# A change to a kernel

A Trainium2 kernel in raw Bass. Each change is traced through the code before it is run; then its result is given, and at the end why.

## The inputs

From the reference program:

~~~python
kernel_name = 'mk_hybrid_d1_jaxref_r8_7d6f32'
~~~

The reference program's inputs, by name, type and shape:

~~~text
L0_attn_a_x: float32 [8, 512, 128]
L0_attn_a_gamma: float32 [128]
L0_attn_a_beta: float32 [128]
L0_attn_a_W_in: float32 [128, 512]
L0_attn_a_W_conv: float32 [256, 4]
L0_attn_a_b_conv: float32 [256]
L0_attn_a_W_x: float32 [256, 40]
L0_attn_a_W_dt: float32 [8, 256]
L0_attn_a_b_dt: float32 [256]
L0_attn_a_A_log: float32 [256, 16]
L0_attn_a_Dskip: float32 [256]
L0_attn_a_W_out: float32 [256, 128]
L0_attn_b_W1: float32 [128, 512]
L0_attn_b_b1: float32 [512]
L0_attn_b_W2: float32 [128, 512]
L0_attn_b_b2: float32 [512]
L0_attn_b_Wz: float32 [512, 512]
L0_attn_b_bz: float32 [512]
L0_attn_b_Wh: float32 [512, 512]
L0_attn_b_bh: float32 [512]
L0_attn_b_Wo: float32 [512, 128]
L0_attn_b_bo: float32 [128]
L0_ffn_w_up: float32 [512, 128]
L0_ffn_w_down: float32 [128, 512]
~~~

## The kernel

This version passes the check below. Parts that the changes do not touch are left out, as marked.

~~~python
from contextlib import ExitStack
import concourse.bass as bass
from concourse import mybir
F32 = mybir.dt.float32
F32R = mybir.dt.float32r
ALU = mybir.AluOpType
ACT = mybir.ActivationFunctionType
AX_X = mybir.AxisListType.X
P = 128
ROWS, SEQ, D = 8, 512, 128
TILES = SEQ // P
INNER = 256
HALVES = INNER // P
STATE = 16
TAPS = 4
RANK = 8
FF = 512
# ... lines 18 to 35 stand in the diff
        return [p for p in BANKS[WORK_BANK[product]] if LAG[p[0]] <= r < LAG[p[0]] + ROWS]
    if isinstance(i, int):
        return sum(len(there(r)) for r in range(i)) + there(i).index(product) + 1
    every = there(FIRST_FULL)
    before = sum(len(there(r)) for r in range(FIRST_FULL))
    return (i - FIRST_FULL) * len(every) + before + every.index(product) + 1
def build(nc, x, gamma, beta, W_in, W_conv, b_conv, W_x, W_dt, b_dt, A_log, Dskip, W_out,
          W1, b1, W2, b2, Wz, bz, Wh, bh, Wo, bo, w_up, w_down, out):
    ctx = ExitStack()
    with ctx:
        def sb(name, shape, dt=F32):
            return ctx.enter_context(nc.sbuf_tensor(name, shape, dt))
        def sem(name):
            return ctx.enter_context(nc.semaphore(name))
        def flat(a):
            return a.rearrange("p a b -> p (a b)")
        ident = sb("ident", [P, P])
# ... lines 53 to 61 left out
        win_hi, win_lo = sb("win_hi", [P, 2 * INNER], F32R), sb("win_lo", [P, 2 * INNER], F32R)
# ... lines 63 to 65 left out
        wout_sb = sb("wout_sb", [P, HALVES, D])
# ... lines 67 to 70 left out
        b1_c, b2_c, bz_c, bh_c = (sb(n, [P, FB]) for n in ("b1_c", "b2_c", "bz_c", "bh_c"))
# ... lines 72 to 83 left out
        base_tok = sb("base_tok", [P, TILES, D])
        h_hi, h_lo = sb("h_hi", [P, SEQ], F32R), sb("h_lo", [P, SEQ], F32R)
# ... lines 86 to 89 left out
        dtu = sb("dtu", [P, HALVES, SEQ])
        b_all = sb("b_all", [P, 2, SEQ])
        inflow = sb("inflow", [P, 2, HALVES, SEQ])
        state = sb("state", [P, 3, HALVES, SEQ])
        sp_relu = dtu
        conv = sp_abs = state[:, 2, :, :]
        skip_u = inflow[:, 1, :, :]
        gated = inflow[:, 0, :, :]
        gated_tok = z_tok
        x1_tok, x2_tok, x2b_tok = (sb(n, [P, TILES, D]) for n in ("x1_tok", "x2_tok", "x2b_tok"))
        x3_tok = sb("x3_tok", [P, TILES, D])
        out_tok = x3_tok
        NORMS = (1, 2, 3)
        stat = {m: sb("stat%d" % m, [P, TILES, 6]) for m in NORMS}
        mv = {m: sb("mv%d" % m, [P, TILES, 2]) for m in NORMS}
        vv = {m: sb("vv%d" % m, [P, 2, TILES]) for m in NORMS}
# ... lines 106 to 120 stand in the diff
        rscale = {c: sb("rscale_" + c, [P, TILES]) for c in "ac"}
        in_f = act_b
        in_hi, in_lo = sb("in_hi", [P, FB, SEQ], F32R), sb("in_lo", [P, FB, SEQ], F32R)
# ... lines 124 to 136 stand in the diff
        b_ps, c_ps = pb("b_ps", [P, SEQ]), pb("c_ps", [P, SEQ])
        y_ps = [pb("y_ps0", [P, SEQ]), pb("y_ps1", [P, SEQ])]
        work = [pb("work0", [P, SEQ]), pb("work1", [P, SEQ])]
# ... lines 140 to 142 left out
        s_passed = sem("passed")
# ... lines 144 to 155 left out
        s_ht, s_hhi, s_hlo = sem("h_transposed"), sem("h_hi_ready"), sem("h_lo_ready")
        s_xi, s_z, s_ztok = sem("xi_full"), sem("z_full"), sem("z_tok_ready")
        s_conv, s_u, s_skip, s_y0 = sem("conv_steps"), sem("u_ready"), sem("skip_ready"), sem("y_started")
        s_xdbl, s_xdhi, s_xdlo = sem("xdbl_full"), sem("xd_hi_ready"), sem("xd_lo_ready")
        s_dtp, s_sparg, s_spexp, s_spln = (sem("dt_full"), sem("softplus_args"), sem("softplus_exp"),
                                           sem("softplus_ln"))
        s_dt, s_dtu, s_zero = sem("dt_ready"), sem("dtu_ready"), sem("zero_ready")
        s_bps, s_cps, s_ball = sem("b_full"), sem("c_full"), sem("b_copied")
        s_dA, s_inflow, s_scan, s_read, s_acc = (sem("decay_ready"), sem("inflow_ready"), sem("scan_done"),
                                                 sem("read_ready"), sem("acc_done"))
        s_gtok, s_gt, s_gated = sem("gated_tok_ready"), sem("gated_transposed"), sem("gated_ready")
        s_mix, s_x1 = sem("mix_full"), sem("x1_ready")
        s_full = [sem("work_full0"), sem("work_full1")]
        s_evac = [sem("work_evac0"), sem("work_evac1")]
# ... lines 170 to 175 left out
        s_inlo, s_keep, s_gate1, s_hid, s_mixed, s_x2b = (sem("in_lo_ready"), sem("keep_ready"), sem("gate1_ready"),
                                                          sem("hid_ready"), sem("mixed_ready"), sem("x2b_ready"))
        def wait(eng, s, value):
            if not (isinstance(value, int) and value == 0):
                eng.wait_ge(s, value)
        def full(eng, i, p):
            wait(eng, s_full[WORK_BANK[p]], mark(i, p))
        def evacuated(eng, i, p):
            wait(eng, s_evac[WORK_BANK[p]], mark(i, p))
        def bank_free(eng, i, p):
            wait(eng, s_evac[WORK_BANK[p]], mark(i, p) - 1)
        def work_of(p):
            return work[WORK_BANK[p]]
        def made(p):
            return s_full[WORK_BANK[p]], 1
        def emptied(p):
# ... lines 192 to 215 stand in the diff
        block = ctx.enter_context(nc.Block())
        W_MIX, W_TAIL = 16 * (9 + 2 + 4), 16 * (9 + TILES)
        @block.sync
        def _(sp):
            def load_x(b):
                wait(sp, s_htok, b)
                wait(sp, s_base, b)
# ... lines 223 to 269 left out
        def _(pool):
# ... lines 271 to 279 left out
            def prepare(i, s):
# ... lines 281 to 290 left out
            def mix_root(b):
                pool.wait_ge(s_mvv, b + 1)
                pool.tensor_tensor(flat(m_root[:, :, :]), flat(m_vv[:, :, :]), minus_half[:, :], ALU.pow
                                   ).then_inc(s_mroot, 1)
            def mix_base(b):
                pool.wait_ge(s_mgs, 2 * b + 2)
                wait(pool, s_x1, b)
                pool.sem_inc(s_passed)
                for j in range(TILES):
                    last = pool.tensor_scalar(base_tok[:, j, :], x_tok[:, j, :], m_gain[:, j:j + 1],
                                              m_shift[:, j:j + 1], ALU.mult, ALU.add)
                last.then_inc(s_base, 1)
            def mix_h_lo(b):
# ... lines 304 to 339 stand in the diff
                pool.tensor_tensor(flat(root[m][:, :, :]), flat(vv[m][:, :, :]),
                                   (minus_half if m == 2 else plus_half)[:, :], ALU.pow).then_inc(s_root[m], 1)
            def ffn_sumsq(t, c):
                sq = square[c]
                pool.wait_ge(s_sq[c], FB * t + 4)
                pool.tensor_tensor(sq[:, 0:2, :], sq[:, 0:2, :], sq[:, 2:4, :], ALU.add).then_inc(s_sq2[c], 1)
                pool.wait_ge(s_sq2[c], t + 1)
                pool.tensor_tensor(sq_sum[c], sq[:, 0, :], sq[:, 1, :], ALU.add).then_inc(s_sqsum[c], 1)
            def ffn_rms(i, c):
# ... lines 349 to 368 stand in the diff
                    evacuated(pool, i, "b.out")
                pool.tensor_tensor(x2b_tok[:, :, :], x2_tok[:, :, :], bo_tok[:, :, :], ALU.add).then_inc(s_x2b, 1)
# ... lines 371 to 400 stand in the diff
                if (i, s) == (0, SCAN + 1):
                    act.wait_ge(s_w_tail, W_TAIL)
                    act.activation(w12_hi[:, :], w12_f, ACT.Copy).then_inc(s_hi12, 1)
                    act.wait_ge(s_w_zh, 32)
                if i == 0 and s in (SCAN + 3, SCAN + 5, SCAN + 7, SCAN + 9):
                    k = (s - SCAN - 3) // 2
                    act.activation(wzh_hi[:, k, :], wzh_f[:, k, :], ACT.Copy).then_inc(s_hizh, 1)
                if (i, s) == (0, SCAN + 11):
                    act.wait_ge(s_tern_t, 1)
                    act.activation(up_t[:, :], work[0][:, :], ACT.Copy).then_inc(s_tern, 1)
                    act.wait_ge(s_tern_t, 2)
                    act.activation(flat(down_t[:, :, :]), work[1][:, :], ACT.Copy).then_inc(s_tern, 1)
            def mix_h(b):
                act.wait_ge(s_ht, b + 1)
                act.activation(h_f, b_ps[:, :], ACT.Identity, bias=beta_c[:, 0:1], scale=gamma_c[:, 0:1])
# ... lines 416 to 422 stand in the diff
                act.activation(u[:, h, :], conv[:, h, :], ACT.Silu).then_inc(s_u, 1)
            def mix_xd(b):
                act.wait_ge(s_xdbl, b + 1)
                act.activation(xd[:, :], b_ps[:, :], ACT.Copy).then_inc(s_xdhi, 1)
            def mix_softplus(b):
                for h in range(HALVES):
                    act.wait_ge(s_dtp, HALVES * b + h + 1)
# ... lines 430 to 441 left out
            def mix_decay(b, n):
                if n == 0:
                    act.wait_ge(s_dt, b + 1)
                    act.wait_ge(s_zero, b + 1)
                else:
                    act.wait_ge(s_scan, STATE * b + n)
                act.activation(dA[:, 0, :], dt[:, 0, :], ACT.Exp, scale=decay_c[:, 0, n:n + 1])
                act.activation(dA[:, 1, 1:SEQ], dt[:, 1, 1:SEQ], ACT.Exp, scale=decay_c[:, 1, n:n + 1]
# ... lines 450 to 467 stand in the diff
                    mix_decay(b, 0)
                if 0 <= n < STATE - 1:
# ... lines 470 to 475 left out
            def norm_hi(i, m):
                p = {1: "a.norm1", 2: "a.norm2", 3: "b.norm3"}[m]
                full(act, i, p)
                act.activation(n_hi[m][:, :], work_of(p)[:, :], ACT.Copy).then_inc(s_nhi[m], 1)
            def ffn_gelu(i, c, j):
                p = c + ".up%d" % j
                full(act, i, p)
                act.activation(gelu[c][:, j, :], work_of(p)[:, :], ACT.Gelu).then_inc(*emptied(p))
            def ffn_square(i, c, j):
# ... lines 485 to 491 stand in the diff
                    act.activation(in_hi[:, j, :], work_of(p)[:, :], ACT.Silu, bias=b1_c[:, j:j + 1]
                                   ).then_inc(*emptied(p))
                else:
                    act.activation(skip_f[:, j - FB, :], work_of(p)[:, :], ACT.Silu, bias=b2_c[:, j - FB:j - FB + 1]
                                   ).then_inc(*emptied(p))
            def gru_gate(i, j):
                p = "b.z%d" % j
                full(act, i, p)
                if j >= 2:
# ... lines 501 to 534 stand in the diff
                dve.wait_ge(s_eye, 2)
                dve.tensor_tensor(pick[:, :], ident[:, 0:2 * STATE], ident[:, 2 * STATE:4 * STATE], ALU.add
                                  ).then_inc(s_pick, 1)
                dve.wait_ge(s_w_mix, W_MIX)
                dve.tensor_copy(win_hi[:, :], win_f).then_inc(s_win_hi, 1)
                dve.tensor_copy(wdt_hi[:, :], wdt_f[:, :]).then_inc(s_wdt_hi, 1)
                dve.wait_ge(s_win_hi, 1)
                dve.tensor_tensor(win_lo[:, :], win_f, win_hi[:, :].bitcast(F32), ALU.subtract).then_inc(s_win, 1)
# ... lines 543 to 547 left out
            def prepare(i, s):
# ... lines 549 to 568 left out
            def mix_norm(b):
# ... lines 570 to 582 left out
            def mix_apply(b):
                dve.wait_ge(s_mroot, b + 1)
                wait(dve, s_base, b)
                dve.tensor_scalar(m_gain[:, :], m_root[:, 0, :], 1.0, None, ALU.add).then_inc(s_mgs, 1)
                dve.scalar_tensor_tensor(m_shift[:, :], m_mv[:, :, 0], -1.0, m_root[:, 0, :], ALU.mult, ALU.mult
                                         ).then_inc(s_mgs, 1)
                wait(dve, s_hlo, b)
                for j in range(TILES):
                    last = dve.tensor_scalar(h_tok[:, j, :], x_tok[:, j, :], m_mv[:, j, 0:1], m_root[:, 1, j:j + 1],
# ... lines 592 to 598 stand in the diff
                        if s == 0:
                            dve.wait_ge(s_xi, HALVES * b + h + 1)
                            dve.tensor_scalar(conv[:, h, :], dA[:, h, :], w, b_conv_c[:, h:h + 1], ALU.mult, ALU.add
                                              ).then_inc(s_conv, 1)
                        else:
                            dve.wait_ge(s_conv, HALVES * TAPS * b + HALVES * (s - 1) + h + 1)
                            dve.scalar_tensor_tensor(conv[:, h, s:SEQ], dA[:, h, 0:SEQ - s], w, conv[:, h, s:SEQ],
                                                     ALU.mult, ALU.add).then_inc(s_conv, 1)
            def mix_skip(b):
                dve.wait_ge(s_u, HALVES * b + HALVES)
                for h in range(HALVES):
                    last = dve.tensor_scalar(skip_u[:, h, :], u[:, h, :], skip_c[:, h:h + 1], None, ALU.mult)
                last.then_inc(s_skip, 1)
            def mix_xd_lo(b):
                dve.wait_ge(s_xdhi, b + 1)
                for q in (32, 96):
                    last = dve.tensor_tensor(xd[q:q + 32, :], b_ps[q:q + 32, :], xd[q:q + 32, :].bitcast(F32),
                                             ALU.subtract)
                last.then_inc(s_xdlo, 1)
# ... lines 618 to 623 stand in the diff
                if n >= 3:
                    dve.wait_ge(s_acc, STATE * b + n - 2)
                dve.tensor_tensor_scan(flat(state[:, n % 3, :, :]), flat(dA[:, :, :]), flat(inflow[:, n % 2, :, :]),
                                       0.0, ALU.mult, ALU.add).then_inc(s_scan, 1)
            def mix_read(b, n):
                dve.wait_ge(s_scan, STATE * b + n + 1)
                dve.wait_ge(s_cps, STATE * b + n + 1)
# ... lines 631 to 633 left out
            def mix_gate(b):
                dve.wait_ge(s_acc, STATE * b + STATE)
                dve.wait_ge(s_ztok, 2 * b + 2)
                for i in range(2):
                    at = flat(z_tok[:, 2 * i:2 * i + 2, :])
                    dve.tensor_tensor(at, y_ps[i][:, :], at, ALU.mult).then_inc(s_gtok, 1)
# ... lines 640 to 667 stand in the diff
                    last = dve.bn_stats(stat[m][:, j, :], src[:, j, :])
                last.then_inc(s_stat[m], 1)
                dve.wait_ge(s_stat[m], t + 1)
                dve.sem_inc(s_passed)
# ... lines 672 to 678 left out
            def norm_apply(t, m, src):
                dve.wait_ge(s_root[m], t + 1)
                by = root[m][:, 0, :]
                if m != 2:
                    dve.scalar_tensor_tensor(den[m][:, :], root[m][:, 1, :], RMS_EPS, root[m][:, 0, :],
                                             ALU.mult, ALU.add).then_inc(s_den[m], 1)
                    dve.wait_ge(s_den[m], t + 1)
                    dve.reciprocal(scale[m][:, :], den[m][:, :]).then_inc(s_scale[m], 1)
# ... lines 687 to 693 stand in the diff
                p = {1: "a.norm1", 2: "a.norm2", 3: "b.norm3"}[m]
                dve.wait_ge(s_nhi[m], t + 1)
                dve.tensor_tensor(n_lo[m][:, :], work_of(p)[:, :], n_hi[m][:, :].bitcast(F32), ALU.subtract
# ... lines 697 to 713 left out
                last.then_inc(*emptied(p))
            def gru_new(i, t, j):
# ... lines 716 to 733 stand in the diff
                dve.wait_ge(s_x2b, t + 1)
                dve.wait_ge(s_out, 16 * t + 16)
                dve.tensor_tensor(flat(x3_tok[:, :, :]), work_of("b.out")[:, :], flat(x2b_tok[:, :, :]), ALU.add
                                  ).then_inc(*emptied("b.out"))
            def a(i, t, s):
# ... lines 739 to 779 stand in the diff
                pe.matmul(dst, w_hi, r_hi, start=start, stop=False)
                pe.matmul(dst, w_lo, r_hi, start=False, stop=False)
                return pe.matmul(dst, w_hi, r_lo, start=False, stop=stop)
            def prepare(i, s):
# ... lines 784 to 796 left out
                if (i, s) == (0, SLOTS - 1):
                    pe.wait_ge(s_tern, 2)
                    pe.wait_ge(s_lo12, 1)
# ... lines 800 to 823 stand in the diff
                    last = pe.matmul(b_ps[:, :], wx_rep[:, h, :], u[:, h, :], start=(h == 0), stop=(h == HALVES - 1))
                last.then_inc(s_xdbl, 1)
            def mix_dtp(b):
                pe.wait_ge(s_xdlo, b + 1)
                for h in range(HALVES):
                    pe.matmul(dA[:, h, :], wdt_hi[:, cols(h)], xd[:, :], start=True, stop=False)
                    pe.matmul(dA[:, h, :], wdt_lo[:, cols(h)], xd[:, :], start=False, stop=True).then_inc(s_dtp, 1)
            def y_region(j, h):
                at = (j % 2) * INNER + h * P
                return y_ps[j // 2][:, at:at + P]
            def mix_skip(b):
                pe.wait_ge(s_skip, b + 1)
                pe.wait_ge(s_ztok, 2 * b + 2)
                for j in range(TILES):
                    for h in range(HALVES):
                        last = pe.matmul(y_region(j, h), skip_u[:, h, cols(j)], ident[:, :], is_transpose=True,
                                         start=(j % 2 == 0 and h == 0), stop=False, skip_group_check=True)
                last.then_inc(s_y0, 1)
            def mix_bn(b, n):
                if n:
                    pe.wait_ge(s_ball, STATE * b + n)
                pe.matmul(b_ps[:, :], pick[:, n:n + 1].broadcast_to([P, P]), xd[:, :], start=True, stop=True).then_inc(s_bps, 1)
            def mix_cn(b, n):
                if n:
                    pe.wait_ge(s_read, STATE * b + n)
                pe.matmul(c_ps[:, :], pick[:, STATE + n:STATE + n + 1].broadcast_to([P, P]), xd[:, :], start=True, stop=True).then_inc(s_cps, 1)
            def mix_acc(b, n):
                pe.wait_ge(s_read, STATE * b + n + 1)
                for h in range(HALVES):
                    for j in range(TILES):
# ... lines 854 to 884 stand in the diff
                    mix_bn(b, n + 2)
                if 1 <= n <= STATE:
                    if n < STATE:
# ... lines 888 to 900 stand in the diff
                m = {"a": 1, "c": 3}[c]
# ... lines 902 to 910 left out
            def ffn_down(i, c, part):
                p = c + ".down"
                if part == 0:
                    evacuated(pe, i, c + ".up2")
                    evacuated(pe, i, c + ".up3")
                    bank_free(pe, i, p)
                for k in range(FB):
                    last = pe.matmul(work_of(p)[:, cols(part)], gelu[c][:, k, cols(part)], down_t[:, k, :],
                                     start=(k == 0), stop=(k == FB - 1))
                if part == TILES - 1:
                    last.then_inc(*made(p))
            def ffn_sumsq(i, t, c):
# ... lines 923 to 925 left out
                for j in range(TILES):
                    last = pe.matmul(work_of(p)[:, j:j + 1], sq_sum[c][:, cols(j)], ones[:, 0:1],
# ... lines 928 to 936 stand in the diff
            def gru_gate(i, t, which, j, k):
                p = "b.%s%d" % (which, j)
                if p == "b.z0":
                    pe.wait_ge(s_inlo, FB * t + k + 1)
                if k == 0:
                    bank_free(pe, i, p)
                at = (which == "h") * FF + j * P
                last = three(work_of(p)[:, :], wzh_hi[:, k, at:at + P], wzh_lo[:, k, at:at + P],
                             in_hi[:, k, :], in_lo[:, k, :], start=(k == 0), stop=(k == FB - 1))
                if k == FB - 1:
                    last.then_inc(*made(p))
            def gru_out(i, t, part):
                p = "b.out"
                if part == 0:
                    pe.wait_ge(s_mixed, FB * t + FB)
                    bank_free(pe, i, p)
                for k in range(FB):
                    last = pe.matmul(work_of(p)[:, cols(part)], mixed[:, k, cols(part)], wo_sb[:, k, :],
# ... lines 955 to 1005 stand in the diff
    import numpy as np
# ... lines 1007 to 1025 left out
~~~

## The check

Each version is built for the chip and then run in the instruction-level simulator with its race detector on. The run must end, and the outputs must be finite and agree with the reference within bounds. A version can fail by a data race, a semaphore race, a deadlock, NaN or inf, wrong values, a read of memory that it has not written, or a refusal by the build. The simulator fills memory that was never written with NaN and refuses most reads of bytes that still belong to an earlier tile. The race detector takes semaphore waits and drains, with what follows from them, as order. Queue order serves between TensorE's matmuls and transposes, except in the row-tile case below; on another engine it does not order a compute instruction's write after an earlier compute instruction's read, whatever the distance. It also counts as data races, when nothing orders them, two engines on one PSUM bank and 32-partition quadrant, reads included; two matmuls from different row tiles of one tiling mode into one bank and quadrant; and two Pool instructions in which different Q7 cores both read or both write the same 16 partitions, the cores being counted from each operand's start partition. A wait on an engine's compute instruction covers its earlier compute instructions. Most reads of SBUF or PSUM bytes last written under another tensor's name are refused, padding included.

## Change 1, to the kernel above

~~~diff
--- before.py
+++ after.py
@@ -18,18 +18,17 @@
 FB = FF // P
 LN_EPS = 1e-5
 RMS_EPS = 1e-8
-GATE_EVAC = (5, 7, 13, 15)
-NEW_EVAC = (6, 10, 14, 17)
-SCAN = 6
+SCAN = 4
 BACK = SCAN + STATE
-SLOTS = BACK + 2
+SLOTS = BACK + 3
+GATE_SLOTS, KEEP_SLOTS, NEW_SLOTS = (4, 6, 9, 14), (5, 7, 10, 15), (5, 7, 12, 16)
 LAG = {"a": 1, "b": 2, "c": 3}
 FIRST_FULL = 3
 ROUNDS = ROWS + 3
-BANKS = (["b.in0", "b.in2", "b.in4", "b.in6", "a.norm1", "a.up1", "a.up3", "c.up1", "c.up3", "a.sumsq",
-          "c.sumsq", "b.h0", "a.down", "c.down", "b.h2", "a.norm2", "b.out"],
-         ["b.in1", "b.in3", "b.in5", "b.in7", "a.up0", "a.up2", "c.up0", "c.up2", "b.z0", "b.z1", "b.h1",
-          "b.z2", "b.z3", "b.h3", "b.norm3"])
+BANKS = (["a.norm1", "c.up1", "c.up3", "a.up1", "a.up3", "b.h0", "b.h1", "a.sumsq", "a.down",
+          "c.sumsq", "c.down", "a.norm2", "b.norm3", "a.in0", "a.in2", "a.in4", "a.in6"],
+         ["c.up0", "c.up2", "a.up0", "a.up2", "b.z0", "b.z1", "b.z2", "b.h2", "b.z3", "b.h3",
+          "b.out", "a.in1", "a.in3", "a.in5", "a.in7"])
 WORK_BANK = {p: k for k in range(2) for p in BANKS[k]}
 def mark(i, product):
     def there(r):
@@ -106,15 +105,16 @@
         root = {m: sb("root%d" % m, [P, 2, TILES]) for m in NORMS}
         den = {m: sb("den%d" % m, [P, TILES]) for m in NORMS}
         scale = {m: sb("scale%d" % m, [P, TILES]) for m in NORMS}
-        n_tok = {m: sb("n_tok%d" % m, [P, TILES, D]) for m in NORMS}
+        n_tok = sb("n_tok", [P, TILES, D])
         n_hi = {m: sb("n_hi%d" % m, [P, SEQ], F32R) for m in NORMS}
         n_lo = {m: sb("n_lo%d" % m, [P, SEQ], F32R) for m in NORMS}
         wide = sb("wide", [P, 2 * FB, SEQ])
         act_b = sb("act_b", [P, FB, SEQ])
+        square_c = sb("square_c", [P, FB, SEQ])
         mixed = sb("mixed", [P, FB, SEQ])
         gelu = {"a": wide[:, 0:FB, :], "c": act_b}
-        square = {"a": wide[:, FB:2 * FB, :], "c": mixed}
-        sq_sum = {"a": wide[:, FB, :], "c": mixed[:, 0, :]}
+        square = {"a": wide[:, FB:2 * FB, :], "c": square_c}
+        sq_sum = {"a": wide[:, FB, :], "c": square_c[:, 0, :]}
         ms = {c: sb("ms_" + c, [P, TILES]) for c in "ac"}
         rms = {c: sb("rms_" + c, [P, TILES]) for c in "ac"}
         rden = {c: sb("rden_" + c, [P, TILES]) for c in "ac"}
@@ -124,13 +124,12 @@
         skip_f = sb("skip_f", [P, FB, SEQ])
         gate = sb("gate", [P, 2, SEQ])
         keep = sb("keep", [P, 2, SEQ])
-        hid = sb("hid", [P, 2, SEQ])
         win_f = dtu[:, 0, :]
         w12_f = flat(skip_f[:, 0:2, :])
         wzh_f = flat(wide[:, :, :]).rearrange("p (k n) -> p k n", k=FB)
         up_raw, up_sign = x2_tok, x2b_tok
-        down_raw, down_sign = flat(x3_tok[:, :, :]), flat(n_tok[2][:, :, :])
-        below = flat(n_tok[3][:, :, :])
+        down_raw, down_sign = flat(x3_tok[:, :, :]), flat(x1_tok[:, :, :])
+        below = flat(n_tok[:, :, :])
         def pb(name, shape):
             return ctx.enter_context(nc.psum_tensor(name, shape, F32))
         dA = pb("dA", [P, HALVES, SEQ])
@@ -192,24 +191,28 @@
             return s_evac[WORK_BANK[p]], 1
         def cols(j):
             return slice(j * P, (j + 1) * P)
-        def rounds(eng, mix, a, b, c, extra=None):
-            def one(i, chains):
+        def rounds(eng, pre, mix, a, b, c, extra=None):
+            def one(i, parts):
                 for s in range(SLOTS):
-                    if "m" in chains:
+                    if "p" in parts:
+                        pre(i + 1, s)
+                    if "m" in parts:
                         mix(i, s)
-                    if "a" in chains:
+                    if "a" in parts:
                         a(i, i - 1, s)
-                    if "c" in chains:
+                    if "c" in parts:
                         c(i, i - 3, s)
-                    if "b" in chains:
+                    if "b" in parts:
                         b(i, i - 2, s)
-                    if extra is not None and isinstance(i, int):
+                    if extra is not None and isinstance(i, int) and i >= 0:
                         extra(i, s)
-            one(0, "m")
-            one(1, "ma")
-            one(2, "mab")
-            with eng.Fori(FIRST_FULL, ROWS) as i:
-                one(i, "mabc")
+            one(-1, "p")
+            one(0, "pm")
+            one(1, "pma")
+            one(2, "pmab")
+            with eng.Fori(FIRST_FULL, ROWS - 1) as i:
+                one(i, "pmabc")
+            one(ROWS - 1, "mabc")
             one(ROWS, "abc")
             one(ROWS + 1, "bc")
             one(ROWS + 2, "c")
@@ -304,36 +307,22 @@
                 pool.wait_ge(s_hhi, b + 1)
                 wait(pool, s_z, 2 * b)
                 pool.tensor_tensor(h_lo[:, :], h_f, h_hi[:, :].bitcast(F32), ALU.subtract).then_inc(s_hlo, 1)
-            def mix_dt(b):
-                pool.wait_ge(s_spln, b + 1)
-                wait(pool, s_dA, STATE * b)
-                pool.tensor_tensor(dt[:, :, :], sp_relu[:, :, :], sp_abs, ALU.add).then_inc(s_dt, 1)
-                pool.wait_ge(s_dt, b + 1)
-                pool.tensor_tensor(dtu[:, :, :], dt[:, :, :], u[:, :, :], ALU.mult).then_inc(s_dtu, 1)
-                pool.wait_ge(s_dtu, b + 1)
             def mix_inflow(b, n):
                 pool.wait_ge(s_ball, STATE * b + n + 1)
-                if n == 0:
-                    wait(pool, s_mix, b)
-                if n == 1:
-                    pool.wait_ge(s_y0, b + 1)
-                if n >= 2:
-                    pool.wait_ge(s_scan, STATE * b + n - 1)
+                pool.wait_ge(s_scan, STATE * b + n - 1)
                 pool.tensor_tensor(inflow[:, n % 2, :, :], dtu[:, :, :],
                                    b_all[:, n % 2, :].unsqueeze(1).broadcast_to([P, HALVES, SEQ]), ALU.mult
                                    ).then_inc(s_inflow, 1)
+            def pre(b, s):
+                if s == 16:
+                    mix_root(b)
+                if s == 20:
+                    mix_h_lo(b)
             def mix(b, s):
                 n = s - SCAN
-                if s == 0:
-                    mix_root(b)
                 if s == 1:
                     mix_base(b)
-                if s == 2:
-                    mix_h_lo(b)
-                if s == 5:
-                    mix_dt(b)
-                    mix_inflow(b, 0)
-                if 0 <= n < STATE - 1:
+                if 1 <= n < STATE - 1:
                     mix_inflow(b, n + 1)
             def norm_root(t, m):
                 pool.wait_ge(s_vv[m], t + 1)
@@ -349,20 +338,16 @@
                 evacuated(pool, i, c + ".sumsq")
                 pool.tensor_tensor(rms[c][:, :], ms[c][:, :], plus_half[:, 0:TILES], ALU.pow).then_inc(s_rms[c], 1)
             def gru_in_lo(i, j):
-                evacuated(pool, i, "b.in%d" % j)
+                evacuated(pool, i, "a.in%d" % j)
                 pool.tensor_tensor(in_lo[:, j, :], in_f[:, j, :], in_hi[:, j, :].bitcast(F32), ALU.subtract
                                    ).then_inc(s_inlo, 1)
-            def gru_keep(i, t, j):
-                evacuated(pool, i, "b.z%d" % j)
+            def gru_keep(t, j):
+                pool.wait_ge(s_gate1, FB * t + j + 1)
                 if j >= 2:
                     pool.wait_ge(s_hid, FB * t + j - 1)
                 pool.sem_inc(s_passed)
-                pool.tensor_scalar(keep[:, j % 2, :], gate[:, j % 2, :], -0.5, 0.5, ALU.mult, ALU.add
+                pool.tensor_scalar(keep[:, j % 2, :], gate[:, j % 2, :], -0.5, 1.0, ALU.mult, ALU.add
                                    ).then_inc(s_keep, 1)
-                pool.wait_ge(s_keep, FB * t + j + 1)
-                pool.sem_inc(s_passed)
-                pool.tensor_scalar(gate[:, j % 2, :], gate[:, j % 2, :], 1.0, 1.0, ALU.mult, ALU.add
-                                   ).then_inc(s_gate1, 1)
             def x2b(i, t):
                 evacuated(pool, i, "a.down")
                 if not isinstance(i, int) or i >= LAG["b"]:
@@ -371,30 +356,30 @@
             def a(i, t, s):
                 if s == 0:
                     norm_root(t, 1)
-                if s == 4:
+                if s == 6:
                     ffn_sumsq(t, "a")
-                if s == 6:
+                if s == 9:
                     ffn_rms(i, "a")
-                if s == 10:
+                if s == 12:
                     norm_root(t, 2)
-                if s == 21:
+                if s == 19:
                     x2b(i, t)
-            def b(i, t, s):
-                if s == 1:
+                if s == 22:
                     for j in range(FB):
                         gru_in_lo(i, j)
-                if s in GATE_EVAC:
-                    gru_keep(i, t, GATE_EVAC.index(s))
-                if s == 20:
+            def b(i, t, s):
+                if s in KEEP_SLOTS:
+                    gru_keep(t, KEEP_SLOTS.index(s))
+                if s == 18:
                     norm_root(t, 3)
             def c(i, t, s):
-                if s == 4:
+                if s == 8:
                     ffn_sumsq(t, "c")
-                if s == 6:
+                if s == 13:
                     ffn_rms(i, "c")
             pool.wait_ge(s_const, 3)
             pool.wait_ge(s_w_tail, W_TAIL)
-            rounds(pool, mix, a, b, c, prepare)
+            rounds(pool, pre, mix, a, b, c, prepare)
         @block.scalar
         def _(act):
             def prepare(i, s):
@@ -416,7 +401,7 @@
                 act.activation(h_hi[:, :], b_ps[:, :], ACT.Identity, bias=beta_c[:, 0:1], scale=gamma_c[:, 0:1]
                                ).then_inc(s_hhi, 1)
             def mix_z(b, i):
-                act.wait_ge(s_z, 2 * b + i + 1)
+                act.wait_ge(s_z, 2 * b + 2 - i)
                 act.activation(flat(z_tok[:, 2 * i:2 * i + 2, :]), y_ps[i][:, :], ACT.Silu).then_inc(s_ztok, 1)
             def mix_u(b, h):
                 act.wait_ge(s_conv, HALVES * TAPS * b + HALVES * (TAPS - 1) + h + 1)
@@ -450,18 +435,20 @@
                                ).then_inc(s_dA, 1)
             def mix_gated(b, h):
                 act.wait_ge(s_gt, HALVES * b + h + 1)
-                act.activation(gated[:, h, :], dA[:, h, :], ACT.Copy).then_inc(s_gated, 1)
+                act.activation(gated[:, h, :], (b_ps, c_ps)[h][:, :], ACT.Copy).then_inc(s_gated, 1)
+            def pre(b, s):
+                if s == 19:
+                    mix_h(b)
             def mix(b, s):
                 n = s - SCAN
-                if s == 2:
-                    mix_h(b)
-                if s == 4:
-                    mix_z(b, 0)
-                    mix_z(b, 1)
+                if s == 0:
                     mix_u(b, 0)
                     mix_u(b, 1)
+                    mix_z(b, 1)
+                    mix_z(b, 0)
+                if s == 1:
                     mix_xd(b)
-                if s == 5:
+                if s == 3:
                     mix_softplus(b)
                     mix_b(b, 0)
                     mix_b(b, 1)
@@ -485,7 +472,7 @@
                 evacuated(act, i, c + ".up%d" % j)
                 act.activation(square[c][:, j, :], gelu[c][:, j, :], ACT.Square).then_inc(s_sq[c], 1)
             def gru_in(i, j):
-                p = "b.in%d" % j
+                p = "a.in%d" % j
                 full(act, i, p)
                 if j < FB:
                     act.activation(in_f[:, j, :], work_of(p)[:, :], ACT.Silu, bias=b1_c[:, j:j + 1])
@@ -501,34 +488,38 @@
                     evacuated(act, i, "b.h%d" % (j - 2))
                 act.activation(gate[:, j % 2, :], work_of(p)[:, :], ACT.Tanh, scale=0.5, bias=bzh_c[:, j:j + 1]
                                ).then_inc(*emptied(p))
+                evacuated(act, i, p)
+                act.activation(gate[:, j % 2, :], gate[:, j % 2, :], ACT.Copy, bias=1.0).then_inc(s_gate1, 1)
             def a(i, t, s):
+                if s == 1:
+                    norm_hi(i, 1)
                 if s == 2:
-                    norm_hi(i, 1)
-                if s == 3:
                     for j in range(FB):
                         ffn_gelu(i, "a", j)
-                    for j in range(FB):
-                        ffn_square(i, "a", j)
-                if s == 15:
+                if s in (4, 5):
+                    ffn_square(i, "a", 2 * s - 8)
+                    ffn_square(i, "a", 2 * s - 7)
+                if s == 16:
                     norm_hi(i, 2)
+                if s in (21, 22):
+                    for j in range(4 * (s - 21), 4 * (s - 21) + 4):
+                        gru_in(i, j)
             def b(i, t, s):
-                if s in (0, 1):
-                    for j in range(4 * s, 4 * s + 4):
-                        gru_in(i, j)
-                if s in GATE_EVAC:
-                    gru_gate(i, GATE_EVAC.index(s))
-                if s == 21:
+                if s in GATE_SLOTS:
+                    gru_gate(i, GATE_SLOTS.index(s))
+                if s == 19:
                     norm_hi(i, 3)
             def c(i, t, s):
-                if s == 3:
+                if s == 1:
                     act.wait_ge(s_inlo, FB * (min(t + 2, ROWS) if isinstance(t, int) else t + 2))
                     for j in range(FB):
                         ffn_gelu(i, "c", j)
-                    for j in range(FB):
-                        ffn_square(i, "c", j)
+                if s in (6, 7):
+                    ffn_square(i, "c", 2 * s - 12)
+                    ffn_square(i, "c", 2 * s - 11)
             act.wait_ge(s_w_mix, W_MIX)
             act.activation(decay_c[:, :, :], decay_c[:, :, :], ACT.Exp).then_inc(s_expA, 1)
-            rounds(act, mix, a, b, c, prepare)
+            rounds(act, pre, mix, a, b, c, prepare)
         @block.vector
         def _(dve):
             def prepare_mix():
@@ -592,7 +583,8 @@
                                              ALU.subtract, ALU.mult)
                 last.then_inc(s_htok, 1)
             def mix_conv(b):
-                wait(dve, s_acc, STATE * b)
+                if not (isinstance(b, int) and b == 0):
+                    dve.wait_ge(s_acc, STATE * b - 1)
                 for s in range(TAPS):
                     for h in range(HALVES):
                         w = taps_c[:, h, TAPS - 1 - s:TAPS - s]
@@ -618,6 +610,22 @@
             def mix_zero(b):
                 dve.wait_ge(s_sparg, HALVES * b + HALVES)
                 dve.tensor_scalar(dA[:, 1, 0:1], ones[:, 0:1], 0.0, None, ALU.mult).then_inc(s_zero, 1)
+            def mix_dt(b):
+                dve.wait_ge(s_spln, b + 1)
+                wait(dve, s_dA, STATE * b)
+                dve.tensor_tensor(dt[:, :, :], sp_relu[:, :, :], sp_abs, ALU.add).then_inc(s_dt, 1)
+                dve.wait_ge(s_dt, b + 1)
+                dve.tensor_tensor(dtu[:, :, :], dt[:, :, :], u[:, :, :], ALU.mult).then_inc(s_dtu, 1)
+            def mix_inflow(b, n):
+                dve.wait_ge(s_dtu, b + 1)
+                dve.wait_ge(s_ball, STATE * b + n + 1)
+                if n == 0:
+                    wait(dve, s_mix, b)
+                else:
+                    dve.wait_ge(s_y0, b + 1)
+                dve.tensor_tensor(inflow[:, n, :, :], dtu[:, :, :],
+                                  b_all[:, n, :].unsqueeze(1).broadcast_to([P, HALVES, SEQ]), ALU.mult
+                                  ).then_inc(s_inflow, 1)
             def mix_scan(b, n):
                 dve.wait_ge(s_dA, STATE * b + n + 1)
                 dve.wait_ge(s_inflow, STATE * b + n + 1)
@@ -640,28 +648,32 @@
             def mix_x1(b):
                 dve.wait_ge(s_mix, b + 1)
                 dve.wait_ge(s_base, b + 1)
-                dve.tensor_tensor(flat(x1_tok[:, :, :]), b_ps[:, :], flat(base_tok[:, :, :]), ALU.add
+                dve.tensor_tensor(flat(x1_tok[:, :, :]), y_ps[0][:, :], flat(base_tok[:, :, :]), ALU.add
                                   ).then_inc(s_x1, 1)
+            def pre(b, s):
+                if s == 16:
+                    mix_norm(b)
+                if s == 17:
+                    mix_apply(b)
+                if s == BACK + 1:
+                    mix_conv(b)
             def mix(b, s):
                 n = s - SCAN
-                if s == 0:
-                    mix_norm(b)
                 if s == 1:
-                    mix_apply(b)
+                    mix_xd_lo(b)
+                    mix_skip(b)
                 if s == 3:
-                    mix_conv(b)
-                if s == 4:
-                    mix_skip(b)
-                    mix_xd_lo(b)
-                if s == 5:
                     mix_zero(b)
+                    mix_dt(b)
+                    mix_inflow(b, 0)
+                    mix_inflow(b, 1)
                 if 0 <= n < STATE:
                     mix_scan(b, n)
                 if 1 <= n <= STATE:
                     mix_read(b, n - 1)
                 if s == BACK:
                     mix_gate(b)
-                if s == BACK + 1:
+                if s == BACK + 2:
                     mix_x1(b)
             def norm_stats(t, m, src):
                 for j in range(TILES):
@@ -687,7 +699,7 @@
                     dve.wait_ge(s_scale[m], t + 1)
                     by = scale[m]
                 for j in range(TILES):
-                    last = dve.tensor_scalar(n_tok[m][:, j, :], src[:, j, :], mv[m][:, j, 0:1], by[:, j:j + 1],
+                    last = dve.tensor_scalar(n_tok[:, j, :], src[:, j, :], mv[m][:, j, 0:1], by[:, j:j + 1],
                                              ALU.subtract, ALU.mult)
                 last.then_inc(s_ntok[m], 1)
             def norm_lo(i, t, m):
@@ -716,18 +728,16 @@
                 p = "b.h%d" % j
                 full(dve, i, p)
                 dve.wait_ge(s_gate1, FB * t + j + 1)
-                if j >= 2:
-                    dve.wait_ge(s_mixed, FB * t + j - 1)
-                dve.scalar_tensor_tensor(hid[:, j % 2, :], work_of(p)[:, :], bh_c[:, j:j + 1], gate[:, j % 2, :],
+                dve.scalar_tensor_tensor(mixed[:, j, :], work_of(p)[:, :], bh_c[:, j:j + 1], gate[:, j % 2, :],
                                          ALU.add, ALU.mult).then_inc(*emptied(p))
             def gru_scan(i, t, j):
                 evacuated(dve, i, "b.h%d" % j)
                 dve.wait_ge(s_keep, FB * t + j + 1)
-                dve.tensor_tensor_scan(hid[:, j % 2, :], keep[:, j % 2, :], hid[:, j % 2, :], 0.0,
+                dve.tensor_tensor_scan(mixed[:, j, :], keep[:, j % 2, :], mixed[:, j, :], 0.0,
                                        ALU.mult, ALU.add).then_inc(s_hid, 1)
             def gru_mixed(t, j):
                 dve.wait_ge(s_hid, FB * t + j + 1)
-                dve.scalar_tensor_tensor(mixed[:, j, :], hid[:, j % 2, :], 0.5, skip_f[:, j, :], ALU.mult, ALU.add
+                dve.scalar_tensor_tensor(mixed[:, j, :], mixed[:, j, :], 0.5, skip_f[:, j, :], ALU.mult, ALU.add
                                          ).then_inc(s_mixed, 1)
             def gru_out(i, t):
                 full(dve, i, "b.out")
@@ -739,41 +749,41 @@
                 if s == 0:
                     dve.wait_ge(s_x1, t + 1)
                     norm_stats(t, 1, x1_tok)
+                    norm_apply(t, 1, x1_tok)
                 if s == 1:
-                    norm_apply(t, 1, x1_tok)
-                if s == 2:
                     norm_lo(i, t, 1)
-                if s == 5:
+                if s == 8:
                     ffn_ms(i, "a")
-                if s == 9:
+                if s == 11:
                     ffn_out(i, t, "a", x1_tok, x2_tok)
                     evacuated(dve, i, "a.down")
                     norm_stats(t, 2, x2_tok)
-                if s == 10:
+                if s == 13:
                     norm_apply(t, 2, x2_tok)
-                if s == 15:
+                if s == 17:
                     norm_lo(i, t, 2)
             def b(i, t, s):
-                if s in NEW_EVAC:
-                    j = NEW_EVAC.index(s)
+                if s in NEW_SLOTS:
+                    j = NEW_SLOTS.index(s)
                     gru_new(i, t, j)
                     gru_scan(i, t, j)
                     gru_mixed(t, j)
-                if s == 20:
+                if s == 18:
                     gru_out(i, t)
                     evacuated(dve, i, "b.out")
                     norm_stats(t, 3, x3_tok)
-                if s == 21:
+                if s == 19:
                     norm_apply(t, 3, x3_tok)
+                if s == 20:
                     norm_lo(i, t, 3)
             def c(i, t, s):
-                if s == 5:
+                if s == 12:
                     ffn_ms(i, "c")
-                if s == 12:
+                if s == 15:
                     ffn_out(i, t, "c", x3_tok, out_tok)
             dve.wait_ge(s_const, 3)
             prepare_mix()
-            rounds(dve, mix, a, b, c, prepare)
+            rounds(dve, pre, mix, a, b, c, prepare)
         @block.tensor
         def _(pe):
             def three(dst, w_hi, w_lo, r_hi, r_lo, start=True, stop=True):
@@ -800,24 +810,27 @@
                     pe.wait_ge(s_lozh, FB)
             def mix_ht(b):
                 pe.wait_ge(s_htok, b + 1)
-                wait(pe, s_x1, b)
+                wait(pe, s_ball, STATE * b)
                 for j in range(TILES):
                     last = pe.transpose(b_ps[:, cols(j)], h_tok[:, j, :], ident[:, :])
                 last.then_inc(s_ht, 1)
             def mix_in(b):
                 pe.wait_ge(s_hhi, b + 1)
                 pe.wait_ge(s_hlo, b + 1)
-                wait(pe, s_gated, HALVES * b)
+                wait(pe, s_scan, STATE * b)
                 for h in range(HALVES):
                     three(dA[:, h, :], win_hi[:, cols(h)], win_lo[:, cols(h)], h_hi[:, :], h_lo[:, :]
                           ).then_inc(s_xi, 1)
-            def mix_zin(b):
-                for i in range(2):
-                    for j in (2 * i, 2 * i + 1):
-                        at = slice((j % 2) * INNER, (j % 2 + 1) * INNER)
-                        last = three(y_ps[i][:, at], h_hi[:, cols(j)], h_lo[:, cols(j)],
-                                     win_hi[:, INNER:2 * INNER], win_lo[:, INNER:2 * INNER])
-                    last.then_inc(s_z, 1)
+            def mix_zin(b, i):
+                if i == 1:
+                    wait(pe, s_gtok, 2 * b)
+                else:
+                    wait(pe, s_x1, b)
+                for j in (2 * i, 2 * i + 1):
+                    at = slice((j % 2) * INNER, (j % 2 + 1) * INNER)
+                    last = three(y_ps[i][:, at], h_hi[:, cols(j)], h_lo[:, cols(j)],
+                                 win_hi[:, INNER:2 * INNER], win_lo[:, INNER:2 * INNER])
+                last.then_inc(s_z, 1)
             def mix_xdbl(b):
                 pe.wait_ge(s_u, HALVES * b + HALVES)
                 for h in range(HALVES):
@@ -854,31 +867,41 @@
                         last = pe.matmul(y_region(j, h), state[:, n % 3, h, cols(j)], ident[:, :], is_transpose=True,
                                          start=False, stop=(n == STATE - 1), skip_group_check=True)
                 last.then_inc(s_acc, 1)
-            def mix_out(b):
+            def mix_gt(b):
                 pe.wait_ge(s_gtok, 2 * b + 2)
+                if isinstance(b, int) and b == ROWS - 1:
+                    pe.wait_ge(s_ball, STATE * b + STATE)
+                else:
+                    pe.wait_ge(s_hhi, b + 2)
                 for h in range(HALVES):
                     for j in range(TILES):
-                        last = pe.transpose(dA[:, h, cols(j)], gated_tok[:, j, cols(h)], ident[:, :])
+                        last = pe.transpose((b_ps, c_ps)[h][:, cols(j)], gated_tok[:, j, cols(h)], ident[:, :])
                     last.then_inc(s_gt, 1)
+            def mix_out(b):
                 pe.wait_ge(s_gated, HALVES * b + HALVES)
                 for j in range(TILES):
                     for h in range(HALVES):
-                        last = pe.matmul(b_ps[:, cols(j)], gated[:, h, cols(j)], wout_sb[:, h, :],
+                        last = pe.matmul(y_ps[0][:, cols(j)], gated[:, h, cols(j)], wout_sb[:, h, :],
                                          start=(h == 0), stop=(h == HALVES - 1))
                 last.then_inc(s_mix, 1)
+            def pre(b, s):
+                if s == 19:
+                    mix_ht(b)
+                if s == BACK:
+                    mix_in(b)
+                if s == BACK + 2:
+                    mix_zin(b, 1)
             def mix(b, s):
                 n = s - SCAN
+                if s == 0:
+                    mix_zin(b, 0)
                 if s == 1:
-                    mix_ht(b)
+                    mix_xdbl(b)
+                if s == 2:
+                    mix_dtp(b)
                 if s == 3:
-                    mix_in(b)
-                    mix_zin(b)
-                if s == 4:
-                    mix_xdbl(b)
-                if s == 5:
-                    mix_dtp(b)
+                    mix_bn(b, 0)
                     mix_skip(b)
-                    mix_bn(b, 0)
                     mix_bn(b, 1)
                     mix_cn(b, 0)
                 if 0 <= n < STATE - 2:
@@ -888,13 +911,15 @@
                         mix_cn(b, n)
                     mix_acc(b, n - 1)
                 if s == BACK + 1:
+                    mix_gt(b)
+                if s == BACK + 2:
                     mix_out(b)
             def norm_t(i, t, m):
                 p = {1: "a.norm1", 2: "a.norm2", 3: "b.norm3"}[m]
                 pe.wait_ge(s_ntok[m], t + 1)
                 bank_free(pe, i, p)
                 for j in range(TILES):
-                    last = pe.transpose(work_of(p)[:, cols(j)], n_tok[m][:, j, :], ident[:, :])
+                    last = pe.transpose(work_of(p)[:, cols(j)], n_tok[:, j, :], ident[:, :])
                 last.then_inc(*made(p))
             def ffn_up(i, c, j):
                 p = c + ".up%d" % j
@@ -928,9 +953,9 @@
                                      start=True, stop=True)
                 last.then_inc(*made(p))
             def gru_in(i, j):
-                p = "b.in%d" % j
+                p = "a.in%d" % j
                 if j == 0:
-                    evacuated(pe, i - 1, "a.norm2")
+                    evacuated(pe, i, "a.norm2")
                 bank_free(pe, i, p)
                 three(work_of(p)[:, :], w12_hi[:, cols(j)], w12_lo[:, cols(j)], n_hi[2][:, :], n_lo[2][:, :]
                       ).then_inc(*made(p))
@@ -955,51 +980,52 @@
                                      start=(k == 0), stop=(k == FB - 1))
                 if part == TILES - 1:
                     last.then_inc(*made(p))
-            GATES_AT = {3: ("z", 0, (0, 1, 2, 3)), 5: ("h", 0, (0, 1, 2, 3)), 6: ("z", 1, (0, 1, 2, 3)),
-                        8: ("h", 1, (0, 1)), 9: ("h", 1, (2, 3)), 11: ("z", 2, (0, 1)), 12: ("z", 2, (2, 3)),
-                        13: ("h", 2, (0, 1, 2, 3)), 14: ("z", 3, (0, 1, 2, 3)), 16: ("h", 3, (0, 1, 2, 3))}
+            GATES_AT = {3: ("z", 0, (0, 1, 2, 3)), 4: ("h", 0, (0, 1, 2, 3)), 5: ("z", 1, (0, 1, 2, 3)),
+                        6: ("h", 1, (0, 1, 2, 3)), 7: ("z", 2, (0, 1)), 8: ("z", 2, (2, 3)),
+                        10: ("h", 2, (0, 1)), 11: ("h", 2, (2, 3)), 13: ("z", 3, (0, 1, 2, 3)),
+                        15: ("h", 3, (0, 1, 2, 3))}
             def a(i, t, s):
+                if s == 1:
+                    norm_t(i, t, 1)
                 if s == 2:
-                    norm_t(i, t, 1)
-                if s == 3:
                     for j in range(FB):
                         ffn_up(i, "a", j)
-                if s == 5:
+                if s == 8:
                     ffn_sumsq(i, t, "a")
-                if s in (7, 8):
-                    ffn_down(i, "a", 2 * (s - 7))
-                    ffn_down(i, "a", 2 * (s - 7) + 1)
-                if s == 15:
+                if s in (9, 10):
+                    ffn_down(i, "a", 2 * (s - 9))
+                    ffn_down(i, "a", 2 * (s - 9) + 1)
+                if s == 16:
                     norm_t(i, t, 2)
+                if s in (21, 22):
+                    for j in range(4 * (s - 21), 4 * (s - 21) + 4):
+                        gru_in(i, j)
             def b(i, t, s):
-                if s in (0, 1):
-                    for j in range(4 * s, 4 * s + 4):
-                        gru_in(i, j)
                 if s in GATES_AT:
                     which, j, blocks = GATES_AT[s]
                     for k in blocks:
                         gru_gate(i, t, which, j, k)
-                if s in (18, 19):
-                    gru_out(i, t, 2 * (s - 18))
-                    gru_out(i, t, 2 * (s - 18) + 1)
-                if s == 21:
+                if s == 17:
+                    for part in range(TILES):
+                        gru_out(i, t, part)
+                if s == 19:
                     norm_t(i, t, 3)
             def c(i, t, s):
-                if s == 3:
+                if s == 1:
                     for j in range(FB):
                         ffn_up(i, "c", j)
-                if s == 5:
+                if s == 11:
                     ffn_sumsq(i, t, "c")
-                if s in (10, 11):
-                    ffn_down(i, "c", 2 * (s - 10))
-                    ffn_down(i, "c", 2 * (s - 10) + 1)
+                if s in (12, 14):
+                    ffn_down(i, "c", s - 12)
+                    ffn_down(i, "c", s - 11)
             pe.wait_ge(s_const, 3)
             pe.wait_ge(s_eye, 2)
             pe.wait_ge(s_win, 1)
             pe.wait_ge(s_wdt, 1)
             pe.wait_ge(s_pick, 1)
             pe.wait_ge(s_A, 1)
-            rounds(pe, mix, a, b, c, prepare)
+            rounds(pe, pre, mix, a, b, c, prepare)
 _INS = ["x", "gamma", "beta", "W_in", "W_conv", "b_conv", "W_x", "W_dt", "b_dt", "A_log", "Dskip", "W_out",
         "W1", "b1", "W2", "b2", "Wz", "bz", "Wh", "bh", "Wo", "bo", "w_up", "w_down"]
 def kernel(**inputs):
~~~

### Trace

1. The hunks in order.
 - Constants: SCAN 6→4, so BACK=20 and SLOTS=23. The gate slot tables and both BANKS lists are new, and `b.in*` becomes `a.in*`.
 - Buffers: one `n_tok` replaces three, `square_c` is added, `hid` is gone, and `down_sign` and `below` are re-aliased.
 - `rounds` gains `pre(i+1, s)` and a round -1.
 - Pool: loses mix_dt and inflow 0 and 1. `gru_keep` now waits on s_gate1, with constant 1.0, and no longer writes gate.
 - Activation: z order reversed, gated read from b_ps and c_ps, gate+1 done here, new slots.
 - Vector: conv waits on s_acc 16b-1; gains dt and inflow 0 and 1; x1 reads y_ps[0]; GRU works in `mixed`.
 - Tensor: ht, in, zin, gt and out take new banks and waits; GATES_AT and the chain slots move.

2. Space, per partition: two n_tok tiles go (-4 KiB), hid goes (-4 KiB), square_c comes (+8 KiB). The sum is zero.

3. Do the BANKS lists match TensorE issue order? Within a slot the order is pre, mix, a, c, b.
 - Bank 0: norm1 (1), c.up1, c.up3, a.up1, a.up3 (2), h0 (4), h1 (6), a.sumsq (8), a.down (9,10), c.sumsq (11), c.down (12,14), norm2 (16), norm3 (19), in0,2,4,6.
 - Bank 1: c.up0, c.up2, a.up0, a.up2, z0 (3), z1 (5), z2 (7,8), h2 (10,11), z3 (13), h3 (15), out (17), in1,3,5,7.
 - Both equal the lists, and no product is split around another in its bank.

4. Does the early mix work for row b overwrite live PSUM?
 - mix_ht(b), slot 19, waits s_ball 16b, so b_ps has been copied.
 - mix_gt(b-1) waits s_hhi b+1, so h has been read from b_ps. For row 7 it waits s_ball 128.
 - mix_in waits s_scan 16b before dA.
 - `mix_zin(b, 1)` waits s_gtok 2b and `mix_zin(b, 0)` waits s_x1 b, which covers y_ps[0] read by mix_x1.
 - mix_z asks 2b+1 for i=1 and 2b+2 for i=0, matching the reversed production.
 - mix_xdbl overwrites b_ps after s_u, an Activation instruction behind mix_gated. All of these are ordered.

5. Is conv, which is state[:, 2], free at s_acc 16b-1? The last user of slot 2 is n=14, and 16(b-1)+15 = 16b-1. It is exactly enough.

6. s_inflow is now incremented by two engines. VectorE issues inflow 0, inflow 1, scan 0. Pool's n=2 waits s_scan 16b+1, and a wait on scan 0 covers the earlier inflow 1. Next row, scan 15 has already waited for 16b+16. Counts 16b+1, 16b+2, 16b+3 arrive in one order only, so there is no semaphore race here.

7. Shared n_tok: norm2's write (slot 13) follows norm_lo 1 (slot 1), which waits s_nhi, which waits for the norm1 transposes. norm3 (19) follows norm_lo 2 (17). The next norm1 follows norm_lo 3 (20). Each write is ordered after the earlier TensorE reads.

8. `down_sign` in x1_tok: mix_x1(0) waits s_mix, issued by TensorE at slot 22. Activation waits s_tern_t 2 at slot 15, ahead of work on which later mix slots depend, so the transposes precede s_mix. The lines that write down_sign are left out.

9. in_f, in_hi and skip_f are rewritten in slots 21 and 22 of round i. skip_f's last read is gru_mixed j=3 (slot 16), followed by s_mixed, gru_out and the in products. act_b's c.down read is earlier on TensorE. Pool's in_f reads precede gelu c: the wait is FB*(t+2), capped at 32. These are ordered.

10. GRU values: gate is tanh+1, so keep = 1-0.5(tanh+1) = 0.5-0.5 tanh, as before. Working in place in `mixed` is guarded by the evacuation, s_keep and s_hid.

11. gate has two slots. Does anything order Pool's read of gate[0] for j=0 before Activation's Tanh for j=2 into gate[0]?
 - Activation waits full(z2) and, for j>=2, `evacuated(act, i, "b.h%d" % (j - 2))`, which is h0.
 - h0 is emptied by gru_new(0), which waits full(h0) and s_gate1.
 - s_gate1 used to be incremented by Pool after keep, so it covered the keep read. Now the increment comes from Activation's own Copy, and Pool's keep merely waits on the same count.
 - s_keep is awaited only in gru_scan(0), after the increment that releases Activation. The direct edge is gone.

12. Another path to keep 0 is looked for, round by round.
 - Rounds 2 to 7: mix_decay waits s_scan, and by slot 9 the mix scans on VectorE stand behind gru_scan(0) of slot 5. The exact calls are in left-out lines, but this path is plausible.
 - Round 8: TensorE's a.sumsq (slot 8) waits for Pool's sq_sum of slot 6, behind keep 0 (slot 5). The last part of z2 follows it, so full(z2) covers keep 0.

13. Round 9 runs `one(ROWS + 1, "bc")`, without mix or a.
 - TensorE before z2 runs c.up0-3, z0, h0, z1, h1. The h1 bank wait is h0's evacuation, and z2's is z1's evacuation by Activation. c.sumsq is at slot 11, after z2.
 - Activation before slot 9 runs c gelus, gate 0, gate 1 and c squares. None waits on Pool keep or on VectorE beyond gru_new(0).
 - Pool's keep 0 read and Activation's gate 2 write therefore have no ordering chain: gate 2 may start with keep 0 still pending.
 - For j=3, z3's bank wait is h2's evacuation, on VectorE behind scan 1, which waited for keep 1. That pair is covered, leaving j=0 against j=2 in round 9.

14. Is the old value of keep protected? keep 2 waits s_hid for scan 0. Yes.

15. Weighing: the banks, the early mix work, the shared n_tok and the two-engine s_inflow all close. Moving gate+1 from Pool to Activation removed the order that s_gate1 carried from the keep read to the next Tanh. Other chains replace it in rounds with mix or chain a, and none does in round 9. Timing would usually give right numbers, but a detector that counts waits and drains, not timing, should report a write after read on gate. The forecast is a data race.

Verdict before the run: it fails with a data race (chance of passing: 14 in 100).

### Result

The version failed with a data race.

~~~text
RaceCondition: Single-core race (core 0)
WRITE(gate) without proper synchronization with prior op READ(gate) which is Pool instruction #312, but this WRITE is only synchronized with Pool instructions through #311.
Prior Instruction I-707 :  PL TensorScalarPtr out=[dt.float32@keep_set:[[1024, 128], [1, 512]]] in=[dt.float32@gate_set:[[1024, 128], [1, 512]], -0.5, 1] op0=AluOpType.mult reverse0=False op1=AluOpType.add reverse1=False apply_transpose=False is_tensor_scalar_addr=False is_scalar_tensor_tensor=False is_tensor_tensor_scan=False negate_second_output=False  update:S[keep_ready]++1
Current Instruction I-1833 : ACT Activation wait:S[work_evac0]>=128 out=[dt.float32@gate_set:[[1024, 128], [1, 512]]] in=[dt.float32@work1_set:[[512, 128], [1, 512]], dt.float32@bzh_c_set+2:[[4, 128], [1, 1]], 0.5, 0] func=ActivationFunctionType.Tanh  update:S[work_evac1]++1
~~~

## Trying a fix

Step 13 found this fault. Pool #312 (I-707) is the keep read of gate for j=0; Activation I-1833 is the Tanh for j=2. Its `work_evac0` wait of 128 is 80+21+24 earlier products plus c.up1, c.up3 and b.h0 in round 9; coverage stops at Pool #311.

~~~diff
--- before.py
+++ after.py
@@ -487,4 +487,5 @@
                 if j >= 2:
                     evacuated(act, i, "b.h%d" % (j - 2))
+                    act.wait_ge(s_keep, FB * (i - LAG["b"]) + j - 1)
                 act.activation(gate[:, j % 2, :], work_of(p)[:, :], ACT.Tanh, scale=0.5, bias=bzh_c[:, j:j + 1]
                                ).then_inc(*emptied(p))
~~~

Keep j-2 of row t brings s_keep to FB*t+j-1, so Tanh j now follows the Pool read of its gate slot, for j=2 and j=3 in every round. Pool issues those keeps in slots 5 and 7, before Activation's slots 9 and 14, so no wait cycle appears. Across rows, z0 waits on in_lo, behind the older keeps on Pool. The main risk is a second fault hidden in the large rearrangement or its left-out lines. Chance of passing: 77 in 100.

The patched version passed the check.

The pass confirms that the missing wait was the fault the detector met, and no second fault shows; the patched version was not run on a chip. This is a cure: the new `act.wait_ge` holds back each Tanh for j=2 and j=3 until the `keep` that reads its gate slot has completed. It gives up only what overlap the other chains had left between those two instructions, and no part of the change. By the printed lines a wait for `s_hid` at the same count would order them too, since `gru_scan` waits for `s_keep`, but it would also hold the Tanh for the scan; that was not run.

## Why change 1 failed

The deciding rule is that engines are ordered by semaphores only. The Trainium skill's big-picture page calls them independent processors and unsynchronised access to the same memory a real hazard. Before the change Pool raised `s_gate1` after `keep`, so Activation's wait through `gru_new` covered the read as well. On a chip a late Pool would read the new gate and give wrong values; how often is not run.

The trace in hindsight. Steps 11 and 13 decided it and hold: the first followed `s_gate1` from Pool to Activation, the second found the round without a substitute chain.

Step 12 rested partly on left-out calls of `mix_decay`, and for round 8 on an unprinted wait in TensorE's `ffn_sumsq`. Step 8 rested on left-out writers of `down_sign`, and step 4 on an unprinted slot of `mix_gated`, though the printed wait of `mix_out` on `s_gated` puts those reads before the next `mix_xdbl` as well. The patched version's pass supports the banks, the shared `n_tok` and the two-engine `s_inflow` in the simulator, since the patch leaves them alone. "Timing would usually give right numbers" in step 15 is a guess, not run.

To carry over. When an increment moves to another engine, list every earlier read and write on the old engine that waits on it used to cover, and look for another chain to each in every round, the first and last rounds with fewer stages included.
